# Edge-mask ring deepened to four batches, mask building moved earlier in each window, and the row-sum output buffer made smaller

A Trainium2 kernel in raw Bass, reviewed for correctness before it was run.

## The reference

~~~python
import numpy as np
import jax
import jax.numpy as jnp
def _softmax(x, axis=-1):
    return jax.nn.softmax(x, axis=axis)
def _gelu(x):
    return jax.nn.gelu(x, approximate=True)
def _silu(x):
    return jax.nn.silu(x)
def _sigmoid(x):
    return jax.nn.sigmoid(x)
def _layernorm(x, axis=-1, eps=1e-05):
    m = jnp.mean(x, axis=axis, keepdims=True)
    v = jnp.var(x, axis=axis, keepdims=True)
    return (x - m) / jnp.sqrt(v + eps)
def _scatter_add(tgt, idx, src, axis=0):
    return tgt.at[idx].add(src)
def _segment_sum(src, seg, n):
    return jax.ops.segment_sum(src, seg, n)
kernel_name = 'mk_adj_resnorm_d2_adj_r2_c70108'
def setup_inputs(seed: int=0):
    np.random.seed(seed)
    _w = jnp.asarray
    def _rec_inputs():
        import jax
        import jax.numpy as jnp
        _gk = jax.random.key(seed)
        x = 7.22e-05 + 1 * jax.random.normal(jax.random.fold_in(_gk, 1), (16, 512, 128), jnp.float32)
        _w = (1.0 + jnp.arange(512, dtype=jnp.float32)) ** (-0.5)
        _w = _w / _w.mean()
        _pij = jnp.clip(0.015625 * _w[:, None] * _w[None, :], 0.0, 1.0)
        _a = jax.random.uniform(jax.random.fold_in(_gk, 2), (16, 512, 512)) < _pij
        _a = jnp.logical_or(_a, jnp.swapaxes(_a, -1, -2))
        _a = jnp.logical_or(_a, jnp.eye(512, dtype=bool))
        _af = _a.astype(jnp.float32)
        _af = _af * jax.random.uniform(jax.random.fold_in(_gk, 3), (16, 512, 512), jnp.float32, 0.05, 1)
        adj = _af
        _nm = jnp.ones((16, 512), dtype=bool)
        nodemask = jnp.where(_nm, 1.0, 0.0).astype(jnp.float32)
        return (x, adj, nodemask)
    x, adj, nodemask = _rec_inputs()
    def _L0_gnn_setup():
        import jax, jax.numpy as jnp
        import numpy as np
        B, N, F_IN, F_OUT = (32, 512, 128, 128)
        EPS = 1e-08
        key = jax.random.key(seed)
        k1, k2, k3 = jax.random.split(key, 3)
        x = jax.random.normal(k1, (B, N, F_IN), dtype=jnp.float32)
        adj = jax.random.uniform(k2, (B, N, N), dtype=jnp.float32)
        fan_in, fan_out = (2 * F_IN, F_OUT)
        limit = float(np.sqrt(6.0 / (fan_in + fan_out)))
        weight = jax.random.uniform(k3, (2 * F_IN, F_OUT), minval=-limit, maxval=limit, dtype=jnp.float32)
        bias = jnp.zeros((F_OUT,), dtype=jnp.float32)
        return {'x': x, 'adj': adj, 'weight': weight, 'bias': bias}
    _L0_gnn_all = _L0_gnn_setup()
    _L0_gnn_in = {k: v for k, v in _L0_gnn_all.items() if k in ('weight', 'bias')}
    del _L0_gnn_all
    def _L1_gnn_setup():
        import jax, jax.numpy as jnp
        import numpy as np
        B, N, D, C, L = (64, 256, 128, 128, 5)
        EDGE_P = 0.02
        def _gru_cell(m, h, w_ih, w_hh, b_ih, b_hh):
            gi = m @ w_ih.T + b_ih
            gh = h @ w_hh.T + b_hh
            i_r, i_z, i_n = jnp.split(gi, 3, axis=-1)
            h_r, h_z, h_n = jnp.split(gh, 3, axis=-1)
            r = jax.nn.sigmoid(i_r + h_r)
            z = jax.nn.sigmoid(i_z + h_z)
            n = jnp.tanh(i_n + r * h_n)
            return (1.0 - z) * n + z * h
        key = jax.random.key(seed)
        ks = jax.random.split(key, 8)
        x = jax.random.normal(ks[0], (B, N, D), dtype=jnp.float32)
        adj = (jax.random.uniform(ks[1], (B, N, N)) < EDGE_P).astype(jnp.float32)
        mask = jnp.ones((B, N), dtype=jnp.float32)
        s = 1.0 / np.sqrt(C).astype(np.float32)
        weight = jax.random.uniform(ks[2], (L, C, C), minval=-s, maxval=s, dtype=jnp.float32)
        w_ih = jax.random.uniform(ks[3], (3 * C, C), minval=-s, maxval=s, dtype=jnp.float32)
        w_hh = jax.random.uniform(ks[4], (3 * C, C), minval=-s, maxval=s, dtype=jnp.float32)
        b_ih = jax.random.uniform(ks[5], (3 * C,), minval=-s, maxval=s, dtype=jnp.float32)
        b_hh = jax.random.uniform(ks[6], (3 * C,), minval=-s, maxval=s, dtype=jnp.float32)
        return dict(x=x, adj=adj, mask=mask, weight=weight, w_ih=w_ih, w_hh=w_hh, b_ih=b_ih, b_hh=b_hh)
    _L1_gnn_all = _L1_gnn_setup()
    _L1_gnn_in = {k: v for k, v in _L1_gnn_all.items() if k in ('weight', 'w_ih', 'w_hh', 'b_ih', 'b_hh')}
    del _L1_gnn_all
    return {'x': x, 'adj': adj, 'nodemask': nodemask, 'L0_gnn_weight': _L0_gnn_in['weight'], 'L0_gnn_bias': _L0_gnn_in['bias'], 'L1_gnn_weight': _L1_gnn_in['weight'], 'L1_gnn_w_ih': _L1_gnn_in['w_ih'], 'L1_gnn_w_hh': _L1_gnn_in['w_hh'], 'L1_gnn_b_ih': _L1_gnn_in['b_ih'], 'L1_gnn_b_hh': _L1_gnn_in['b_hh']}
def reference(x, adj, nodemask, L0_gnn_weight, L0_gnn_bias, L1_gnn_weight, L1_gnn_w_ih, L1_gnn_w_hh, L1_gnn_b_ih, L1_gnn_b_hh):
    import jax
    import jax.numpy as jnp
    def _L0_gnn_ref(x, adj, weight, bias):
        import jax, jax.numpy as jnp
        import numpy as np
        B, N, F_IN, F_OUT = (32, 512, 128, 128)
        EPS = 1e-08
        adj_norm = adj / (jnp.sum(adj, axis=-1, keepdims=True) + EPS)
        h_neigh = jnp.einsum('bnm,bmf->bnf', adj_norm, x)
        h_concat = jnp.concatenate([x, h_neigh], axis=-1)
        h = jnp.einsum('bnk,ko->bno', h_concat, weight) + bias
        return jax.nn.relu(h)
    def _L1_gnn_ref(x, adj, mask, weight, w_ih, w_hh, b_ih, b_hh):
        import jax, jax.numpy as jnp
        import numpy as np
        B, N, D, C, L = (64, 256, 128, 128, 5)
        EDGE_P = 0.02
        def _gru_cell(m, h, w_ih, w_hh, b_ih, b_hh):
            gi = m @ w_ih.T + b_ih
            gh = h @ w_hh.T + b_hh
            i_r, i_z, i_n = jnp.split(gi, 3, axis=-1)
            h_r, h_z, h_n = jnp.split(gh, 3, axis=-1)
            r = jax.nn.sigmoid(i_r + h_r)
            z = jax.nn.sigmoid(i_z + h_z)
            n = jnp.tanh(i_n + r * h_n)
            return (1.0 - z) * n + z * h
        A = (adj != 0).astype(x.dtype)
        h = x
        for l in range(weight.shape[0]):
            m = jnp.einsum('bnd,de->bne', h, weight[l])
            agg = jnp.einsum('bij,bid->bjd', A, m)
            h = _gru_cell(agg, h, w_ih, w_hh, b_ih, b_hh)
        return h * mask[..., None]
    x = _layernorm(x + _L0_gnn_ref(x, adj, L0_gnn_weight, L0_gnn_bias), axis=-1)
    x = _layernorm(x + _L1_gnn_ref(x, adj, nodemask, L1_gnn_weight, L1_gnn_w_ih, L1_gnn_w_hh, L1_gnn_b_ih, L1_gnn_b_hh), axis=-1)
    return x
_drawn_inputs = setup_inputs
def setup_inputs(seed=0):
    import zlib
    import numpy as np
    out = dict(_drawn_inputs(seed))
    spreads = {'L0_gnn_bias': (0.0, 0.1)}
    factors = {}
    for name, (base, spread) in spreads.items():
        noise = np.random.default_rng([zlib.crc32(name.encode()), seed]).standard_normal(out[name].shape)
        drawn = base * np.exp(spread * noise) if base else spread * noise
        out[name] = jnp.asarray(drawn.astype(out[name].dtype))
    for name, factor in factors.items():
        out[name] = (out[name] * factor).astype(out[name].dtype)
    return out
~~~

## The kernel before

This version passed the check below.

Parts that the change does not touch are left out, as marked.

~~~python
from contextlib import ExitStack
import concourse.bass as bass
from concourse import mybir
ALU = mybir.AluOpType
ACT = mybir.ActivationFunctionType
F32 = mybir.dt.float32
F32R = mybir.dt.float32r
P = 128
LAYERS = 5
LN_EPS = 1e-5
ROW_EPS = 1e-8
UNITS = ((0, 0), (1, 2), (2, 4), (0, 1), (1, 3))
SLOTS = len(UNITS)
LAST = UNITS.index((2, LAYERS - 1))
FIRST_WINDOWS = (((0, 0), None, None, None, (0, 1)),
                 ((0, 0), (1, 2), (0, 1), None, (1, 3)))
LAST_WINDOWS = (((0, 0), (1, 2), (0, 1), (2, 4), (1, 3)),
                ((1, 2), (2, 4), (1, 3), None, None),
                (None, (2, 4), None, None, None))
def units_of(batches, n):
    if 0 <= n < 2:
        return FIRST_WINDOWS[n]
    if batches - 1 <= n < batches + 2:
        return LAST_WINDOWS[n - batches + 1]
    return tuple(u if 0 <= n - u[0] < batches else None for u in UNITS)
def place(batches, batch, layer):
    for n in range(batch, batch + 3):
        if (n - batch, layer) in units_of(batches, n):
            return n, units_of(batches, n).index((n - batch, layer))
def count(batches, n, slot, layers):
    return sum(
        unit is not None and unit[1] in layers
        for m in range(0, n + 1)
        for s, unit in enumerate(units_of(batches, m))
        if m < n or s < slot
    )
class Window:
    def __init__(self, batches, first, trip=None):
        self.batches, self.first, self.trip = batches, first, trip
    def value(self, of_number):
        start = of_number(self.first)
        if self.trip is None:
            return start
        return self.trip * (of_number(self.first + 1) - start) + start
    def batch(self, back):
        return self.value(lambda n: n - back)
    def unit(self, slot):
        return units_of(self.batches, self.first)[slot]
    def unit_before(self, slot):
        if self.first == 1 and slot >= 3:
            return self.unit(2) if slot == 4 else None
        if slot == 0:
            return units_of(self.batches, self.first - 1)[SLOTS - 1]
        return self.unit(slot - 1)
    def next_turned(self, slot):
        if self.first == 1 and slot in (2, 3):
            return (self, 4) if slot == 2 else None
        after = (self, slot + 1) if slot + 1 < SLOTS else (Window(self.batches, self.first + 1, self.trip), 0)
        unit = after[0].unit(after[1])
        return after if unit and unit[1] > 0 else None
    def end_slot(self):
        return 2 if self.batches - 1 <= self.first < self.batches + 1 else 1
    def idles(self):
        return self.first == self.batches + 1
    def prepares(self):
        return -1 <= self.first < self.batches - 1
    def finishes(self):
        return 3 <= self.first < self.batches + 3
    def ramps(self):
        return self.first < 2
    def leads(self):
        return self.first < 1
    def makes_parts(self):
        return self.prepares() and self.first != 0
    def loads(self):
        return -1 <= self.first < self.batches - 2
    def units(self, slot, layers=range(LAYERS)):
        return self.value(lambda n: count(self.batches, n, slot, layers))
    def carried(self, slot):
        return self.units(slot, range(LAYERS - 1))
    def turned(self, slot):
        return self.units(slot, range(1, LAYERS))
    def until_made(self, slot, layers=range(LAYERS)):
        def up_to(n):
            back, layer = units_of(self.batches, n)[slot]
            m, s = place(self.batches, n - back, layer - 1)
            return count(self.batches, m, s + 1, layers)
        return self.value(up_to)
# ... lines 89 to 94 left out
    def freed(self, each=1):
        return self.value(lambda n: each * (n - 2))
    def last_layers(self):
        def up_to(n):
            m, s = place(self.batches, n - 3, LAYERS - 1)
            return count(self.batches, m, s + 1, range(LAYERS))
        return self.value(up_to)
def program(nc, x, xt, adj, adjt, mask, w0, b0, wlt, wiht, whht, gru_b, out):
    B, N, D = x.shape
    C = N // P
    G = 3
    assert D == P and N == 512 and wlt.shape[0] == LAYERS and B >= 6
    with ExitStack() as ctx:
        def sb(name, shape, dtype=F32):
            return ctx.enter_context(nc.sbuf_tensor(name, shape, dtype))
        def bank(name):
            return ctx.enter_context(nc.psum_tensor(name, [P, 512], F32))
        def sem(name):
            return ctx.enter_context(nc.semaphore(name))
        ident = sb("ident", [P, P])
        zeros = sb("zeros", [P, P])
        minus_half = sb("minus_half", [P, C])
        first_sigmoid = sb("first_sigmoid", [P, C])
        mask_cols = sb("mask_cols", [P, B * C])
        bias0 = sb("bias0", [P, D])
        gru_bias = sb("gru_bias", [P, 2 * G])
        bih_cols, bhh_cols = gru_bias[:, 0:G], gru_bias[:, G:2 * G]
        rz_bias = sb("rz_bias", [P, 2])
        w0_in = sb("w0_in", [P, 2 * D])
        w0_hi = sb("w0_hi", [P, 2 * D], F32R)
        w0_lo = sb("w0_lo", [P, 2 * D], F32R)
        wih_t = sb("wih_t", [P, G * D])
        whh_t = sb("whh_t", [P, G * D])
        wl_t = sb("wl_t", [P, LAYERS, D])
        whh_hi = sb("whh_hi", [P, G * D], F32R)
        whh_lo = sb("whh_lo", [P, G * D], F32R)
        wc_hi = sb("wc_hi", [P, LAYERS, G * D], F32R)
        wc_lo = sb("wc_lo", [P, LAYERS, G * D], F32R)
        adj_in = sb("adj_in", [P, C, N])
        adjt_in = sb("adjt_in", [P, C, N])
        xt_in = sb("xt_in", [P, N])
        x_in = sb("x_in", [P, C, D])
        RING, KEPT = 3, 4
        edges = sb("edges", [P, RING, C, N], F32R)
        x1_kept = sb("x1_kept", [P, KEPT, C, D])
        h = [sb(f"h{i}", [P, N]) for i in range(LAYERS + 1)]
        h_hi = [sb(f"h_hi{i}", [P, N], F32R) for i in range(LAYERS)]
        h_lo = [sb(f"h_lo{i}", [P, N], F32R) for i in range(LAYERS)]
        adjt_hi = sb("adjt_hi", [P, C, N], F32R)
        adjt_lo = sb("adjt_lo", [P, C, N], F32R)
        xt_hi = sb("xt_hi", [P, N], F32R)
        xt_lo = sb("xt_lo", [P, N], F32R)
        y_hi = sb("y_hi", [P, C, D], F32R)
        y_lo = sb("y_lo", [P, C, D], F32R)
        own = sb("own", [P, C, D])
        sum_of = sb("sum_of", [P, C, N])
        mean_t = sb("mean_t", [P, N])
        row_sum = sb("row_sum", [P, C])
        row_eps = sb("row_eps", [P, C])
        row_inv = sb("row_inv", [P, C])
        mixed = sb("mixed", [P, C, D])
        pre1 = sb("pre1", [P, C, D])
        stats1 = sb("stats1", [P, C, 6])
        mv1 = sb("mv1", [P, C, 2])
        var1 = sb("var1", [P, C])
        rstd1 = sb("rstd1", [P, C])
        x1 = sb("x1", [P, C, D])
        tok_hi = sb("tok_hi", [P, N], F32R)
        tok_lo = sb("tok_lo", [P, N], F32R)
        agg_hi = sb("agg_hi", [P, N], F32R)
        agg_lo = sb("agg_lo", [P, N], F32R)
        r_gate = sb("r_gate", [P, N])
        z_gate = sb("z_gate", [P, N])
        r_hn = sb("r_hn", [P, N])
        n_pre = sb("n_pre", [P, N])
        n_gate = sb("n_gate", [P, N])
        z_h = sb("z_h", [P, N])
        zm1_n = sb("zm1_n", [P, N])
        pre2 = sb("pre2", [P, C, D])
        stats2 = sb("stats2", [P, C, 6])
        mv2 = sb("mv2", [P, C, 2])
        var2 = sb("var2", [P, C])
        rstd2 = sb("rstd2", [P, C])
        cent2 = sb("cent2", [P, C, D])
        y_out = sb("y_out", [P, C, D])
        ps_tok = bank("ps_tok")
        ps_hn, ps_r, ps_z, ps_in = bank("ps_hn"), bank("ps_r"), bank("ps_z"), bank("ps_in")
        ps_b = [bank(f"ps_b{i}") for i in range(3)]
        s_small = sem("s_small")
        s_bias0 = sem("s_bias0")
        s_weights = sem("s_weights")
        s_adj_in = sem("s_adj_in")
        s_adjt_in = sem("s_adjt_in")
        s_x_in = sem("s_x_in")
# ... lines 189 to 225 left out
        s_tok_lo = sem("s_tok_lo")
        s_agg = sem("s_agg")
        s_agg_hi = sem("s_agg_hi")
        s_agg_lo = sem("s_agg_lo")
# ... lines 230 to 262 left out
        def _(sp):
# ... lines 264 to 269 left out
            def load_adj(b):
                sp.dma_start(adj_in[:], adj[b].rearrange("(c p) m -> p c m", p=P)).then_inc(s_adj_in, 16)
            sp.sem_inc(s_stored, 16)
            load_xt(0)
# ... lines 274 to 278 left out
            def window(w):
                if w.loads():
                    b = w.batch(-2)
                    sp.wait_ge(s_xt_lo, w.prepared(1, 1))
                    load_xt(b)
                    sp.wait_ge(s_adjt_lo, w.prepared(C, C))
                    load_adjt(b)
                if w.finishes():
                    sp.wait_ge(s_out, w.finished(1, 1))
                    sp.dma_start(out[w.batch(3)].rearrange("(c p) d -> p c d", p=P), y_out[:]).then_inc(s_stored, 16)
                if w.loads():
                    b = w.batch(-2)
                    sp.wait_ge(s_pre1, w.prepared(1, 1))
                    load_x(b)
# ... lines 293 to 303 left out
        def _(pool):
# ... lines 305 to 313 left out
            def window(w):
# ... lines 315 to 334 left out
                for slot in range(SLOTS):
                    made = w.unit_before(slot)[1] + 1 if w.unit_before(slot) else None
                    layer = w.unit(slot)[1] if w.unit(slot) else None
                    if w.prepares():
                        if slot == 0 and w.makes_parts():
                            adjt_lo_of(0)
# ... lines 341 to 344 left out
                        if slot == 4:
                            pool.wait_ge(s_x1_hi, w.prepared(1, 1))
                            nc.gpsimd.tensor_tensor(tok_lo[:], x1[:].rearrange("p c d -> p (c d)"),
                                                    raw(tok_hi[:]), ALU.subtract).then_inc(s_x1_lo, 1)
                    if w.prepares() and slot == 3 and not w.leads():
                        rstd1_of_batch()
                    if w.finishes() and (slot == 2 and w.prepares() or slot == 1 and w.idles()):
                        last_norm()
                    if w.unit_before(slot) and made < LAYERS:
                        pool.wait_ge(s_h_hi, w.carried(slot))
                        nc.gpsimd.tensor_tensor(h_lo[made][:], h[made][:], raw(h_hi[made][:]),
                                                ALU.subtract).then_inc(s_h_lo, 1)
                    if slot == 4 and w.prepares() and not w.ramps():
                        pool.wait_ge(s_h0_hi, w.prepared(1, 1))
                        nc.gpsimd.tensor_tensor(h_lo[0][:], h[0][:], raw(h_hi[0][:]),
                                                ALU.subtract).then_inc(s_h0_lo, 1)
                    if w.unit(slot):
                        pool.wait_ge(s_z, w.units(slot + 1))
                        nc.gpsimd.tensor_tensor(z_h[:], z_gate[:], h[layer][:], ALU.mult).then_inc(s_zh, 1)
                    if slot == w.end_slot() and w.finishes() and not w.prepares() and not w.idles():
                        last_norm()
                    if slot == 1 and w.first == -1:
                        adjt_lo_of(0, Window(B, 0))
                        adjt_lo_of(1, Window(B, 0))
                    if slot == 3 and w.leads():
                        rstd1_of_batch()
                    if slot == 4 and w.first == -1:
                        adjt_lo_of(2, Window(B, 0))
                        adjt_lo_of(3, Window(B, 0))
            all_windows(window, pool)
        @block.scalar
        def _(act):
            act.wait_ge(s_const, 2)
            nc.scalar.activation(first_sigmoid[:], minus_half[:], ACT.Sigmoid)
            act.dma_start(wih_t[:], wiht).then_inc(s_weights, 16)
            act.dma_start(wl_t[:], wlt.rearrange("l p d -> p l d")).then_inc(s_weights, 16)
            act.dma_start(whh_t[:], whht).then_inc(s_weights, 16)
            def evacuate(dst, src):
                return nc.scalar.activation(dst, src, ACT.Copy)
            def weights():
                for l in range(LAYERS):
                    act.wait_ge(s_w_prod, l + 1)
                    evacuate(wc_hi[:, l, :], product_bank[l][:, 0:G * D]).then_inc(s_wc_hi, 1)
            def window(w):
                def adjt_hi_of(j):
                    evacuate(adjt_hi[:, j, :], adjt_in[:, j, :]).then_inc(s_adjt_hi, 1)
                def xt_hi_of_batch(w=w):
                    act.wait_ge(s_xt_in, w.prepared(16, 16))
                    evacuate(xt_hi[:], xt_in[:]).then_inc(s_xt_hi, 1)
                def row_sum_of(c):
                    nc.scalar.activation(sum_of[:, c, :], adj_in[:, c, :], ACT.Copy,
                                         accum_out=row_sum[:, c:c + 1]).then_inc(s_row_sum, 1)
                def y_hi_of(half, w=w):
                    act.wait_ge(s_xw, w.prepared(2, half + 1))
                    evacuate(y_hi[:, 2 * half:2 * half + 2, 0:D],
                             ps_b[half][:].rearrange("p (c k d) -> p c k d", c=2, k=2)[:, :, 1, :]).then_inc(s_y_hi, 1)
                def mean_t_of_batch():
                    act.wait_ge(s_nsum, w.prepared(1, 1))
                    evacuate(mean_t[:], ps_b[2][:]).then_inc(s_nsum_out, 1)
                def h0_of_batch():
                    act.wait_ge(s_x1t, w.prepared(1, 1))
                    evacuate(h[0][:], ps_b[1][:]).then_inc(s_h0, 1)
                def h0_hi_of_batch():
                    act.wait_ge(s_h0, w.prepared(1, 1))
                    evacuate(h_hi[0][:], h[0][:]).then_inc(s_h0_hi, 1)
                if w.prepares():
                    kept = act.snap(w.batch(-1) % KEPT)
                for slot in range(SLOTS):
                    made = w.unit_before(slot)[1] + 1 if w.unit_before(slot) else None
                    if w.makes_parts() and slot == 0:
                        xt_hi_of_batch()
                    if w.unit_before(slot):
                        act.wait_ge(s_npre, w.units(slot))
                        nc.scalar.activation(n_gate[:], n_pre[:], ACT.Tanh,
                                             bias=bih_cols[:, 2:3]).then_inc(s_n, 1)
                    if w.unit(slot):
                        act.wait_ge(s_agg, w.units(slot + 1))
                        evacuate(agg_hi[:], ps_tok[:]).then_inc(s_agg_hi, 1)
                    if w.prepares():
                        if slot == 0 and w.makes_parts():
                            act.wait_ge(s_adjt_in, w.prepared(16, 16))
                            adjt_hi_of(0)
                            adjt_hi_of(1)
                            if w.first == -1:
                                adjt_hi_of(2)
                                adjt_hi_of(3)
                        if slot == 0 and w.first == 0:
                            act.wait_ge(s_adj_in, w.prepared(16, 16))
                            row_sum_of(0)
                            row_sum_of(1)
                        if slot == 1 and w.first != 0:
                            act.wait_ge(s_adj_in, w.prepared(16, 16))
                            for c in range(C):
                                row_sum_of(c)
                        if slot == 1 and w.leads():
                            mean_t_of_batch()
                        if slot == 4:
                            if w.first >= 0:
                                act.wait_ge(s_agg, w.units(slot + 1))
                            act.wait_ge(s_x1, w.prepared(C, C))
                            evacuate(tok_hi[:], x1[:].rearrange("p c d -> p (c d)")).then_inc(s_x1_hi, 1)
# ... lines 446 to 451 left out
                    if w.unit_before(slot) and made < LAYERS:
                        act.wait_ge(s_h, w.units(slot))
                        evacuate(h_hi[made][:], h[made][:]).then_inc(s_h_hi, 1)
                    if w.makes_parts() and slot == 0:
                        y_hi_of(0)
                        y_hi_of(1)
                    if w.first == -1 and slot == 0:
                        weights()
                    if w.prepares() and slot == 4 and not w.ramps():
                        h0_of_batch()
                    if w.prepares() and slot == 1 and not w.leads():
                        mean_t_of_batch()
                    if w.first == -1 and slot == 1:
# ... lines 465 to 470 left out
                    if w.unit(slot):
                        act.wait_ge(s_r_sum, w.units(slot + 1))
                        if w.first > 0 or slot > 0:
                            act.wait_ge(s_rhn, w.units(slot))
                        nc.scalar.activation(r_gate[:], ps_r[:], ACT.Sigmoid, bias=rz_bias[:, 0:1]).then_inc(s_r, 1)
                    if w.prepares() and slot == 4:
                        if w.ramps():
                            h0_of_batch()
                        h0_hi_of_batch()
                    if w.unit(slot):
                        act.wait_ge(s_z_sum, w.units(slot + 1))
                        if w.first > 0 or slot > 0:
                            act.wait_ge(s_h, w.units(slot))
                        nc.scalar.activation(z_gate[:], ps_z[:], ACT.Sigmoid, bias=rz_bias[:, 1:2]).then_inc(s_z, 1)
                    if w.prepares():
                        if slot == 0 and w.first >= 1:
                            adjt_hi_of(2)
# ... lines 488 to 493 left out
        def _(dve):
# ... lines 495 to 510 left out
            def window(w):
# ... lines 512 to 542 left out
                def moments1():
                    for c in range(C):
                        nc.vector.bn_aggr(mv1[:, c, :], stats1[:, c, :]).then_inc(s_mv1, 1)
                    dve.wait_ge(s_mv1, w.prepared(C, C))
                    nc.vector.tensor_scalar(var1[:], mv1[:, :, 1], LN_EPS, None, ALU.add).then_inc(s_var1, 1)
                def stats1_of(cs):
                    for c in cs:
                        nc.vector.bn_stats(stats1[:, c, :], pre1[:, c, :]).then_inc(s_stats1, 1)
                def edges_of(cs):
                    for c in cs:
                        nc.vector.tensor_scalar(edges[:, bass.ds(ring, 1), c, :].rearrange("p o m -> p (o m)"),
                                                adj_in[:, c, :], 0.0, None, ALU.not_equal).then_inc(s_edges, 1)
                def pre2_of_batch():
                    dve.wait_ge(s_last, w.finished(1, 1))
                    dve.wait_ge(s_x1_kept, w.finished(1, 1))
                    dve.wait_ge(s_cent2, w.freed())
                    b = w.batch(3)
                    for c in range(C):
                        last = nc.vector.scalar_tensor_tensor(
# ... lines 562 to 566 left out
                def moments2():
                    for c in range(C):
                        nc.vector.bn_aggr(mv2[:, c, :], stats2[:, c, :]).then_inc(s_mv2, 1)
                    dve.wait_ge(s_mv2, w.finished(C, C))
                    nc.vector.tensor_scalar(var2[:], mv2[:, :, 1], LN_EPS, None, ALU.add).then_inc(s_var2, 1)
                def stats2_of_batch():
                    dve.wait_ge(s_end_read, w.finished(1, 1))
                    for c in range(C):
                        nc.vector.bn_stats(stats2[:, c, :], pre2[:, c, :]).then_inc(s_stats2, 1)
                    dve.wait_ge(s_stats2, w.finished(C, C))
                if w.prepares():
                    ring = dve.snap(w.batch(-1) % RING)
                if w.finishes():
                    kept = dve.snap(w.batch(3) % KEPT)
                for slot in range(SLOTS):
                    made = w.unit_before(slot)[1] + 1 if w.unit_before(slot) else None
                    if w.unit_before(slot):
                        dve.wait_ge(s_in_sum, w.units(slot))
                        dve.wait_ge(s_rhn, w.units(slot))
                        nc.vector.tensor_tensor(n_pre[:], ps_in[:], r_hn[:], ALU.add).then_inc(s_npre, 1)
                    if slot == 0 and 0 <= w.first < 3:
                        dve.wait_ge(s_h0_hi, w.young(1, 1))
                        low_part(h_lo[0][:], h[0][:], h_hi[0][:]).then_inc(s_h0_lo, 1)
                    if w.prepares():
                        if slot == 0 and w.makes_parts():
                            xt_lo_of_batch()
# ... lines 593 to 598 left out
                        if slot == 4 and w.leads():
                            residual()
                            stats1_of(range(C))
                            dve.wait_ge(s_stats1, w.prepared(C, C))
                            moments1()
                            if w.first == -1:
                                xw_parts(0, Window(B, 0))
                                xw_parts(1, Window(B, 0))
                        if slot == 3 and not w.ramps():
                            residual()
                            stats1_of((0, 1))
                        if slot == 4 and w.first == 1:
                            dve.wait_ge(s_stats1, w.prepared(C, C))
                            moments1()
                        if slot == 4 and not w.ramps():
                            norm1()
                    if w.unit_before(slot):
                        dve.wait_ge(s_n, w.units(slot))
                        nc.vector.scalar_tensor_tensor(out=zm1_n[:], in0=z_gate[:], scalar=1.0, in1=n_gate[:],
                                                       op0=ALU.subtract, op1=ALU.mult).then_inc(s_zm1n, 1)
                    if slot == 1 and w.idles():
                        pre2_of_batch()
                        stats2_of_batch()
                        moments2()
                    if w.unit(slot):
                        dve.wait_ge(s_agg_hi, w.units(slot + 1))
                        low_part(agg_lo[:], ps_tok[:], agg_hi[:]).then_inc(s_agg_lo, 1)
                    if slot == 4 and w.ramps():
                        norm1()
                        if w.first == -1:
                            edges_of(range(2, C))
                    if slot == 0 and w.first == 0:
                        dve.wait_ge(s_adj_in, w.prepared(16, 16))
                        edges_of(range(C))
                    if w.prepares() and slot == 3 and not w.ramps():
                        stats1_of((2, 3))
                        dve.wait_ge(s_stats1, w.prepared(C, C))
                    if w.unit_before(slot):
                        dve.wait_ge(s_zh, w.units(slot))
                        dve.wait_ge(s_zm1n, w.units(slot))
                        nc.vector.tensor_tensor(h[made][:], z_h[:], zm1_n[:], ALU.subtract).then_inc(s_h, 1)
                    if w.first == -1 and slot == 1:
                        weights()
                    if w.prepares():
                        if slot == 2 and not w.leads():
                            mean_parts()
                        if slot == 3 and not w.ramps():
                            moments1()
                        if slot == 4 and not w.ramps():
                            dve.wait_ge(s_agg, w.units(LAST + 1))
                            edges_of(range(C))
                    if slot == 1 and w.finishes() and not w.idles():
                        pre2_of_batch()
                        if slot == w.end_slot():
                            stats2_of_batch()
                    if w.prepares() and slot == 1:
                        dve.wait_ge(s_row_sum, w.prepared(C, C))
                        nc.vector.tensor_scalar(row_eps[:], row_sum[:], ROW_EPS, None, ALU.add).then_inc(s_rinv, 1)
                    if w.finishes() and slot == w.end_slot() and not w.idles():
                        if slot > 1:
                            stats2_of_batch()
                        moments2()
                        if w.first == B + 2:
                            dve.wait_ge(s_stored, w.freed(16))
                            dve.wait_ge(s_rstd2, w.finished(1, 1))
                            for c in range(C):
                                last = nc.vector.tensor_scalar(y_out[:, c, :], pre2[:, c, :], mv2[:, c, 0:1],
                                                               rstd2[:, c:c + 1], ALU.subtract, ALU.mult)
                            last.then_inc(s_out, 1)
                    if w.next_turned(slot):
                        v, s = w.next_turned(slot)
                        dve.wait_ge(s_tok_hi, v.turned(s + 1))
                        low_part(tok_lo[:], ps_tok[:], tok_hi[:]).then_inc(s_tok_lo, 1)
                    if w.prepares():
                        if slot == 0 and w.makes_parts():
                            xw_parts(0)
                        if slot == 1:
                            dve.wait_ge(s_rinv, w.prepared(2, 1))
                            nc.vector.reciprocal(row_inv[:], row_eps[:]).then_inc(s_rinv, 1)
                    if slot == 2 and w.first == 1:
                        residual()
                    if w.unit(slot):
                        dve.wait_ge(s_r, w.units(slot + 1))
                        nc.vector.scalar_tensor_tensor(out=r_hn[:], in0=ps_hn[:], scalar=bhh_cols[:, 2:3],
                                                       in1=r_gate[:], op0=ALU.add, op1=ALU.mult).then_inc(s_rhn, 1)
                    if slot == 2 and w.first == 1:
                        stats1_of(range(C))
                    if slot == 1 and w.ramps() and w.first != 0:
                        edges_of(range(2) if w.first == -1 else range(C))
            all_windows(window, dve)
        @block.tensor
        def _(pe):
# ... lines 691 to 695 left out
                return nc.tensor.matmul(dst, lhs_lo, rhs_hi, start=False, stop=stop)
            def weights():
                pe.wait_ge(s_weights, 3 * 16)
                for l in range(LAYERS):
                    nc.tensor.matmul(product_bank[l][:, 0:G * D], wl_t[:, l, :], wih_t[:],
                                     start=True, stop=True).then_inc(s_w_prod, 1)
            pe.wait_ge(s_const, 3)
            pe.wait_ge(s_w0, 18)
            def window(w):
                def sums_by_tokens():
                    pe.wait_ge(s_nsum_out, w.prepared(1, 1))
                    for c in range(C):
                        last = turn(ps_b[0][:, c * P:(c + 1) * P], mean_t[:, c * P:(c + 1) * P])
                    last.then_inc(s_nsum_tok, 1)
                def first_state():
                    pe.wait_ge(s_x1, w.prepared(C, C))
                    if w.finishes():
                        pe.wait_ge(s_end_read, w.finished(1, 1))
                    if w.first == -1:
                        pe.wait_ge(s_own, 4)
                    for c in range(C):
                        last = turn(ps_b[1][:, c * P:(c + 1) * P], x1[:, c, :])
                    last.then_inc(s_x1t, 1)
                def own_products(half):
                    for c in range(2):
                        ts = slice((2 * half + c) * P, (2 * half + c + 1) * P)
                        last = split_product(ps_b[half][:, c * 2 * D:(c + 1) * 2 * D], xt_hi[:, ts], xt_lo[:, ts],
                                             w0_hi[:], w0_lo[:], True, True)
                    last.then_inc(s_xw, 1)
                def neighbour_sums(js):
                    for j in js:
                        pe.wait_ge(s_adjt_lo, w.prepared(C, j + 1))
                        last = split_product(ps_b[2][:], y_hi[:, j, :], y_lo[:, j, :], adjt_hi[:, j, :],
                                             adjt_lo[:, j, :], j == 0, j == C - 1)
                    return last
                def gate(dst, g, hi, lo, weights_hi, weights_lo, start, stop):
                    gs = slice(g * D, (g + 1) * D)
                    return split_product(dst[:], weights_hi[:, gs], weights_lo[:, gs], hi[:], lo[:], start, stop)
                ring = [pe.snap(w.batch(back) % RING) if w.first - back >= 0 else None for back in range(RING)]
                def edges_from(c, back):
                    return edges[:, bass.ds(ring[back], 1), c, :].rearrange("p o m -> p (o m)")
                def state_products(slot):
                    layer = w.unit(slot)[1]
                    if layer == 0:
                        if w.first == 0:
                            pe.wait_ge(s_wc_lo, LAYERS)
                            pe.wait_ge(s_whh, 3)
                        pe.wait_ge(s_h0_lo, w.young(1, 1))
                    else:
                        pe.wait_ge(s_h_lo, w.until_made(slot, range(LAYERS - 1)))
                    if w.first > 0 or slot > 0:
                        pe.wait_ge(s_rhn, w.units(slot))
                    gate(ps_hn, 2, h_hi[layer], h_lo[layer], whh_hi, whh_lo, True, True)
                    if w.first > 0 or slot > 0:
                        pe.wait_ge(s_z, w.units(slot))
                    gate(ps_r, 0, h_hi[layer], h_lo[layer], whh_hi, whh_lo, True, False)
                    gate(ps_z, 1, h_hi[layer], h_lo[layer], whh_hi, whh_lo, True, False)
                def last_state():
                    if w.prepares():
                        pe.wait_ge(s_own, w.prepared(2, 2))
                    pe.wait_ge(s_h, w.last_layers())
                    for c in range(C):
                        last = turn(ps_b[1][:, c * P:(c + 1) * P], h[LAYERS][:, c * P:(c + 1) * P])
                    last.then_inc(s_last, 1)
                for slot in range(SLOTS):
                    unit = w.unit(slot)
                    if slot == 1 and w.idles():
                        last_state()
                    layer = w.unit(slot)[1] if w.unit(slot) else None
                    if unit:
                        if layer == 0:
                            if w.first == 0:
                                pe.wait_ge(s_wc_lo, LAYERS)
                            pe.wait_ge(s_edges, w.young(C, C))
                            pe.wait_ge(s_x1_hi, w.young(1, 1))
                        else:
                            pe.wait_ge(s_tok_lo, w.turned(slot + 1))
                        for c in range(C):
# ... lines 774 to 777 left out
                        for c in range(C):
                            last = nc.tensor.matmul(ps_tok[:], tok_lo[:, c * P:(c + 1) * P],
                                                    edges_from(c, unit[0]), start=False, stop=c == C - 1)
                        last.then_inc(s_agg, 1)
                    if w.first == -1 and slot == 1:
                        weights()
                    if w.prepares():
                        if slot == 1:
                            pe.wait_ge(s_own, w.prepared(2, 1))
                            if w.first >= 0:
                                pe.wait_ge(s_nsum_out, w.prepared(1, 0))
                            neighbour_sums((0, 1))
                        if slot == 2 and not w.leads():
                            sums_by_tokens()
                    if slot == 1 and w.finishes() and not w.idles():
                        last_state()
                    if unit:
                        state_products(slot)
                    if w.prepares() and slot == 4 and not w.ramps():
                        first_state()
                    if unit:
                        pe.wait_ge(s_agg_lo, w.units(slot + 1))
                    if w.next_turned(slot):
                        v, s = w.next_turned(slot)
# ... lines 802 to 805 left out
                        last.then_inc(s_tok, 1)
                    if w.prepares():
                        if slot == 0 and w.makes_parts():
                            pe.wait_ge(s_xt_lo, w.prepared(1, 1))
# ... lines 810 to 817 left out
                    if unit:
# ... lines 819 to 821 left out
                        if w.first > 0 or slot > 0:
                            pe.wait_ge(s_npre, w.units(slot))
                        gate(ps_in, 2, agg_hi, agg_lo, wi_hi, wi_lo, True, True).then_inc(s_in_sum, 1)
                    if slot == 4 and w.ramps():
                        first_state()
                    if slot == 1 and w.leads():
# ... lines 828 to 834 left out
def kernel(x, adj, nodemask, L0_gnn_weight, L0_gnn_bias, L1_gnn_weight, L1_gnn_w_ih, L1_gnn_w_hh, L1_gnn_b_ih,
# ... lines 836 to 857 left out
    for name, a in laid_out.items():
        a = _np.ascontiguousarray(a)
        arrays[f"in_{name}_dram"] = a
        args.append(nc.dram_tensor(f"in_{name}_dram", a.shape, _mybir.dt.from_np(a.dtype), kind="ExternalInput").ap())
    args.append(nc.dram_tensor("out_dram", x.shape, _mybir.dt.float32, kind="ExternalOutput").ap())
# ... lines 863 to 865 left out
~~~

## The change

The change builds the next batch's 0/1 edge mask in slot 1 of a steady window instead of slot 4, so `adj_in` is released sooner and the next adjacency load can start earlier. A fourth ring entry means the mask being written never shares storage with the three batches the TensorEngine is still reading. The elementwise output of the row-sum activations, which nothing reads, shrinks from `[P, C, N]` to `[P, N]` to offset part of the larger ring. The TensorEngine still keeps ring indices only for batches 0, 1 and 2 windows back.

~~~diff
--- before.py
+++ after.py
@@ -133,9 +133,9 @@
         adj_in = sb("adj_in", [P, C, N])
         adjt_in = sb("adjt_in", [P, C, N])
         xt_in = sb("xt_in", [P, N])
         x_in = sb("x_in", [P, C, D])
-        RING, KEPT = 3, 4
+        RING, KEPT = 4, 4
         edges = sb("edges", [P, RING, C, N], F32R)
         x1_kept = sb("x1_kept", [P, KEPT, C, D])
         h = [sb(f"h{i}", [P, N]) for i in range(LAYERS + 1)]
         h_hi = [sb(f"h_hi{i}", [P, N], F32R) for i in range(LAYERS)]
@@ -146,9 +146,9 @@
         xt_lo = sb("xt_lo", [P, N], F32R)
         y_hi = sb("y_hi", [P, C, D], F32R)
         y_lo = sb("y_lo", [P, C, D], F32R)
         own = sb("own", [P, C, D])
-        sum_of = sb("sum_of", [P, C, N])
+        sum_of = sb("sum_of", [P, N])
         mean_t = sb("mean_t", [P, N])
         row_sum = sb("row_sum", [P, C])
         row_eps = sb("row_eps", [P, C])
         row_inv = sb("row_inv", [P, C])
@@ -391,9 +391,9 @@
                 def xt_hi_of_batch(w=w):
                     act.wait_ge(s_xt_in, w.prepared(16, 16))
                     evacuate(xt_hi[:], xt_in[:]).then_inc(s_xt_hi, 1)
                 def row_sum_of(c):
-                    nc.scalar.activation(sum_of[:, c, :], adj_in[:, c, :], ACT.Copy,
+                    nc.scalar.activation(sum_of[:], adj_in[:, c, :], ACT.Copy,
                                          accum_out=row_sum[:, c:c + 1]).then_inc(s_row_sum, 1)
                 def y_hi_of(half, w=w):
                     act.wait_ge(s_xw, w.prepared(2, half + 1))
                     evacuate(y_hi[:, 2 * half:2 * half + 2, 0:D],
@@ -636,18 +636,20 @@
                     if w.unit_before(slot):
                         dve.wait_ge(s_zh, w.units(slot))
                         dve.wait_ge(s_zm1n, w.units(slot))
                         nc.vector.tensor_tensor(h[made][:], z_h[:], zm1_n[:], ALU.subtract).then_inc(s_h, 1)
+                    if w.prepares() and slot == 1 and not w.ramps():
+                        dve.wait_ge(s_adj_in, w.prepared(16, 16))
+                        if w.first >= 3:
+                            dve.wait_ge(s_agg, w.last_layers())
+                        edges_of(range(C))
                     if w.first == -1 and slot == 1:
                         weights()
                     if w.prepares():
                         if slot == 2 and not w.leads():
                             mean_parts()
                         if slot == 3 and not w.ramps():
                             moments1()
-                        if slot == 4 and not w.ramps():
-                            dve.wait_ge(s_agg, w.units(LAST + 1))
-                            edges_of(range(C))
                     if slot == 1 and w.finishes() and not w.idles():
                         pre2_of_batch()
                         if slot == w.end_slot():
                             stats2_of_batch()
@@ -730,9 +732,9 @@
                     return last
                 def gate(dst, g, hi, lo, weights_hi, weights_lo, start, stop):
                     gs = slice(g * D, (g + 1) * D)
                     return split_product(dst[:], weights_hi[:, gs], weights_lo[:, gs], hi[:], lo[:], start, stop)
-                ring = [pe.snap(w.batch(back) % RING) if w.first - back >= 0 else None for back in range(RING)]
+                ring = [pe.snap(w.batch(back) % RING) if w.first - back >= 0 else None for back in range(3)]
                 def edges_from(c, back):
                     return edges[:, bass.ds(ring[back], 1), c, :].rearrange("p o m -> p (o m)")
                 def state_products(slot):
                     layer = w.unit(slot)[1]
~~~

## The check

The check is the build for the chip, then a run in the instruction-level simulator with its race detector on. The run must end, and the outputs must be finite and agree with the reference within bounds. The ways it can end:

A. it passes
B. a data race: two accesses to the same memory (SBUF, PSUM or DRAM) that nothing orders, a PSUM bank conflict among them
C. a semaphore race: a wait that different increments can meet, or an increment or clear that is not ordered with a wait and can change what the wait sees
D. deadlock or hang: instructions wait on each other for ever, whether the build finds the cycle, the simulator stops, or the run times out
E. NaN or inf turns up in an output or on the way
F. wrong values: finite, but they differ from the reference by more than the check allows
G. a read of memory that was never written or still holds another tile's data, or an access out of bounds
H. the build refuses the kernel: no space, an operand or instruction that the hardware rules do not allow, or a check of the builder such as low-precision accumulation
I. the chip stops the program with an error

## The review, before the run

**Ring reuse (`edges`).** DVE writes batch n+1 into entry (n+1)%4 during window n.
- PE reads batches n, n-1 and n-2 in that window. These are three other entries, and `range(3)` matches that.
- The previous owner of the entry is batch n-3. Its layer 4 runs in window n-1, slot 2.
- `dve.wait_ge(s_agg, w.last_layers())` counts units through exactly that slot. For n=3 the count is 2+4+3 = 9, and for n=4 it is 14, a step of 5, so the trip interpolation holds.
- `s_agg` is incremented on the last `tok_lo` matmul, after every read of the entry.
- For n=2, batch 3 takes fresh entry 3, so skipping the wait is right. `finishes()` already changes at `first` = 3, so a rolled loop cannot sensibly straddle `w.first >= 3`.

**Coverage of batches.** Windows -1, 0 and 1 keep their own `edges_of` calls. Windows 2 to 14 use the new one. Each batch still gives four `s_edges` increments, so `w.young(C, C)` on PE is unchanged.

**`adj_in`.** DVE now waits `s_adj_in` directly. This is needed because the new place comes before the `s_row_sum` wait that used to imply it.
- The overwriting load must not pass ACT's row sums. SP waits `s_pre1` first. For these windows that comes from `residual()` in slot 3, after DVE's slot-1 wait on `s_row_sum`, so this order survives.
- The `s_edges` wait before `load_adj` is in omitted lines. The old slot-4 placement already required it.

**Deadlock.** In window n, slot 1, DVE has already passed window n-1, slot 2, so the `s_agg` value has been reached. The load it awaits depends only on window n-1 work, `s_out`, `s_pre1` and the previous masks among it. No cycle found.

**Semaphore race.** `s_agg` has one incrementing engine. The next `adj_in` load follows this batch's masks, so two loads do not share `s_adj_in` in flight.

**Space.** The ring grows 8 KiB and `sum_of` gives back 6 KiB. The listed SBUF tensors total about 189,100 bytes per partition. The Trainium skill's SBUF page gives about 208 KiB usable.

**Numerics.** Mask values, row sums and matmul order are unchanged. `sum_of` is never read.

**`sum_of`, the least trusted place.** Before, the four activations of a batch wrote disjoint slices `sum_of[:, c, :]`. Now each writes all of `sum_of[:]`:

`for c in range(C): row_sum_of(c)`

Between c and c+1 ACT executes no wait. `s_row_sum` is incremented each time, but ACT does not wait on it here. Four instructions therefore write the same 2 KiB per partition, ordered only by issue on one engine.

Elsewhere ACT and DVE do not treat issue order as completion. ACT waits on its own `s_h0` before reading `h[0]`. DVE waits on its own `s_mv1`, `s_stats2` and `s_zm1n`. Those are read-after-write cases, so they do not prove the detector's rule for write-after-write.

The Trainium skill's ScalarE page says back-to-back ACTIVATEs overlap by about 93 ns, so a start need not follow the earlier completion. The overwritten data is unused, so values would stay right. A detector that asks for a completed earlier write before a second write to the same bytes would still report it, first in window -1, slot 1. Writes from different windows are ordered through DVE and ACT waits, so only the group within one batch is exposed.

No visible line closes this. It would pass only if the detector accepts in-order writes from one engine. Four slices, or an `s_row_sum` wait between the activations, would remove the doubt.

Chances: A 42%, B 49%, C 2%, D 2%, E 1%, F 1%, G 1%, H 2%, I 0%.

Forecast: B.

## The result

The version failed with a data race.

~~~text
RaceCondition: Single-core race (core 0)
WRITE(sum_of) without proper synchronization with prior op WRITE(sum_of) which is Activation instruction #17, but this WRITE is only synchronized with Activation instructions through #5.
Prior Instruction I-416 : ACT Activation wait:S[s_adj_in]>=16 out=[dt.float32@sum_of_set:[[512, 128], [1, 512]], dt.float32@row_sum_set:[[4, 128], [1, 1]]] in=[dt.float32@adj_in_set:[[2048, 128], [1, 512]], 0, 1, 0] func=ActivationFunctionType.Copy  update:S[s_row_sum]++1
Current Instruction I-417 : ACT Activation out=[dt.float32@sum_of_set:[[512, 128], [1, 512]], dt.float32@row_sum_set+1:[[4, 128], [1, 1]]] in=[dt.float32@adj_in_set+512:[[2048, 128], [1, 512]], 0, 1, 0] func=ActivationFunctionType.Copy  update:S[s_row_sum]++1
~~~

## The repair

A later version passed the same check. Against the failing version:

~~~diff
--- before.py
+++ after.py
@@ -141,19 +141,19 @@
         h_hi = [sb(f"h_hi{i}", [P, N], F32R) for i in range(LAYERS)]
         h_lo = [sb(f"h_lo{i}", [P, N], F32R) for i in range(LAYERS)]
         adjt_hi = sb("adjt_hi", [P, C, N], F32R)
         adjt_lo = sb("adjt_lo", [P, C, N], F32R)
         xt_hi = sb("xt_hi", [P, N], F32R)
         xt_lo = sb("xt_lo", [P, N], F32R)
         y_hi = sb("y_hi", [P, C, D], F32R)
         y_lo = sb("y_lo", [P, C, D], F32R)
         own = sb("own", [P, C, D])
-        sum_of = sb("sum_of", [P, N])
+        sum_of = sb("sum_of", [P, C, N])
         mean_t = sb("mean_t", [P, N])
         row_sum = sb("row_sum", [P, C])
         row_eps = sb("row_eps", [P, C])
         row_inv = sb("row_inv", [P, C])
         mixed = sb("mixed", [P, C, D])
         pre1 = sb("pre1", [P, C, D])
         stats1 = sb("stats1", [P, C, 6])
         mv1 = sb("mv1", [P, C, 2])
         var1 = sb("var1", [P, C])
@@ -386,19 +386,19 @@
                     act.wait_ge(s_w_prod, l + 1)
                     evacuate(wc_hi[:, l, :], product_bank[l][:, 0:G * D]).then_inc(s_wc_hi, 1)
             def window(w):
                 def adjt_hi_of(j):
                     evacuate(adjt_hi[:, j, :], adjt_in[:, j, :]).then_inc(s_adjt_hi, 1)
                 def xt_hi_of_batch(w=w):
                     act.wait_ge(s_xt_in, w.prepared(16, 16))
                     evacuate(xt_hi[:], xt_in[:]).then_inc(s_xt_hi, 1)
                 def row_sum_of(c):
-                    nc.scalar.activation(sum_of[:], adj_in[:, c, :], ACT.Copy,
+                    nc.scalar.activation(sum_of[:, c, :], adj_in[:, c, :], ACT.Copy,
                                          accum_out=row_sum[:, c:c + 1]).then_inc(s_row_sum, 1)
                 def y_hi_of(half, w=w):
                     act.wait_ge(s_xw, w.prepared(2, half + 1))
                     evacuate(y_hi[:, 2 * half:2 * half + 2, 0:D],
                              ps_b[half][:].rearrange("p (c k d) -> p c k d", c=2, k=2)[:, :, 1, :]).then_inc(s_y_hi, 1)
                 def mean_t_of_batch():
                     act.wait_ge(s_nsum, w.prepared(1, 1))
                     evacuate(mean_t[:], ps_b[2][:]).then_inc(s_nsum_out, 1)
                 def h0_of_batch():
~~~

## Which parts matter

Each of these was run through the same check:

- only the part of the repair at lines 150 to 150 (from `sum_of = sb("sum_of", [P, N])`) of the failing version: was refused by the build ("AssertionError: activation free size mismatch: AP[0] has 2048 elements per partition, AP[1] has 512 elements per partition /   line 492, in _: all_windows(window, act) /   line 255, in all_windows: window(Window(B, n))")
- only the part of the repair at lines 395 to 395 (from `nc.scalar.activation(sum_of[:], adj_in[:, c, :], ACT.Copy,`) of the failing version: was refused by the build ("IndexError: too many indices for AP: access pattern is 2-dimensional, but 3 were indexed /   line 492, in _: all_windows(window, act) /   line 255, in all_windows: window(Window(B, n))")

## Why

**Cause.** The change declares `sum_of = sb("sum_of", [P, N])`. `row_sum_of(c)` now calls `nc.scalar.activation(sum_of[:], adj_in[:, c, :], ACT.Copy, ...)`, so all four calls of a batch write the same 512 fp32 columns on all 128 partitions. Before the change, call c wrote its own slice `sum_of[:, c, :]`, and no two calls of a batch overlapped.

**Events.** In slot 1 of the windows that prepare a batch, other than window 0, ACT does `act.wait_ge(s_adj_in, w.prepared(16, 16))` and then `for c in range(C):` `row_sum_of(c)`. There is no wait inside the loop. Each activation increments `s_row_sum`, but in the printed lines only DVE waits on it.

The message matches this pair. I-416 carries `wait:S[s_adj_in]>=16`, reads `adj_in_set` at offset 0 and accumulates into `row_sum_set` at offset 0, so it is c = 0. I-417 carries no wait, reads `adj_in_set+512` and accumulates into `row_sum_set+1`, so it is c = 1. Both write `sum_of_set:[[512, 128], [1, 512]]`. A wait for 16 is met by the first adjacency load alone, which fits window -1, the first place in the printed ACT code where `row_sum_of` is called.

The detector states its ground: the write is "only synchronized with Activation instructions through #5", while the earlier write is #17. Issue order on ACT alone did not count here as ordering for two writes to the same bytes. What counts is a completion that ACT has learned of, through a semaphore or an explicit drain. The `row_sum` outputs do not clash, because each call has its own column.

The numbers agree with the printed code. Counting the sigmoid, three DMAs, one `xt_hi`, four `adjt_hi`, two `y_hi` and five `wc_hi` gives 16 ACT instructions ahead of the first row sum. On that count #5 is `xt_hi`. Some lines are left out and the tool's counting rule is not shown, so this is agreement and not proof.

**Repair.** It restores `sb("sum_of", [P, C, N])` and the output `sum_of[:, c, :]`. The four writes of a batch are disjoint again, which removes the conflict itself and does not merely hide it from the check. The same slice is rewritten for a later batch, and the passing run shows that the detector finds that reuse ordered.

The two lines work only together. The declaration alone leaves `sum_of[:]` with 2048 elements per partition against 512 of input, and the build refuses it. The slice alone asks for three indices on a two-dimensional tensor, and the build refuses that too. Those two runs show that the lines are tied. They do not isolate a second cause.

**Not involved.** `RING, KEPT = 4, 4`, the ring snapshots over `range(3)`, and the mask building moved to slot 1 with `dve.wait_ge(s_agg, w.last_layers())` all remain in the version that passed. The extra 8 KiB per partition for `edges` therefore fits even without the 6 KiB saved on `sum_of`.

**Not settled.** A wait on `s_row_sum` between the activations should also order the four writes of a batch and keep the small buffer. It would make ACT wait for each row sum before the next. This is not run.

## On a chip

Probably no harm to the outputs: no printed line reads `sum_of`, and the sums go to separate columns of `row_sum`, so either order of the overlapping writes leaves the used values alone. The instructions can overlap in time, since the Trainium skill's ScalarE page says back-to-back ACTIVATEs overlap by about 93 ns; that figure does not say whether their writes can land out of order. No run on a chip is shown.

## The review in hindsight

The review chose the right letter and named the conflicting writes. The deciding step was "Between c and c+1 ACT executes no wait. `s_row_sum` is incremented each time, but ACT does not wait on it here." It also placed the first report in window -1, slot 1, which fits the `s_adj_in>=16` in the message. Its view that "only the group within one batch is exposed" fits the repaired version, which reuses each slice for later batches and passes.

The real weakness is the thin margin, 49% against 42% for a pass. The review held that the kernel's own-engine waits are read-after-write cases and "do not prove the detector's rule for write-after-write".

One more piece of evidence lay in the version before. It spent 8 KiB per partition on four separate slices of an output that no printed line reads. That layout serves no printed consumer, and keeping the writes apart is its likely use. Weighing that would have supported a firmer forecast.

The review's conclusion that the ring, `adj_in` and space are sound agrees with the runs, since the deeper ring and the earlier mask building remain in the passing version.

## What to carry to other kernels

When a scratch or unused output buffer is shrunk so that successive instructions write the same bytes, treat it as a write-after-write hazard even if nothing reads it and one engine, other than TensorE, issues every write. The simulator's race detector here did not accept issue order on ScalarE; it wanted an earlier completion known through a semaphore or an explicit drain. For each such group, check whether every instruction has its own slice, or whether an explicit drain, or a wait that is met only after the earlier write has completed, separates the writes; check the reuse of each slice in the next round in the same way. Before saving space on a dead output, ask what its separate slices were keeping apart.
